# Expert tail and final sums: the third accumulator ends early and loads during the experts, buffers laid out anew, two batches' last sums on GpSimd, revised pacing of sends and of the first scaling

A Trainium2 kernel in raw Bass, reviewed for correctness before it was run.

## The reference

~~~python
import numpy as np
import jax
import jax.numpy as jnp
def _softmax(x, axis=-1):
    return jax.nn.softmax(x, axis=axis)
def _gelu(x):
    return jax.nn.gelu(x, approximate=True)
def _silu(x):
    return jax.nn.silu(x)
def _sigmoid(x):
    return jax.nn.sigmoid(x)
def _layernorm(x, axis=-1, eps=1e-05):
    m = jnp.mean(x, axis=axis, keepdims=True)
    v = jnp.var(x, axis=axis, keepdims=True)
    return (x - m) / jnp.sqrt(v + eps)
def _scatter_add(tgt, idx, src, axis=0):
    return tgt.at[idx].add(src)
def _segment_sum(src, seg, n):
    return jax.ops.segment_sum(src, seg, n)
kernel_name = 'mk_adaln_d1_jaxref_r4_25defa'
def setup_inputs(seed: int=0):
    np.random.seed(seed)
    _w = jnp.asarray
    def _L0_attn_setup():
        import jax, jax.numpy as jnp
        import numpy as np
        B, S, D = (2, 512, 256)
        H = 16
        HD = D // H
        WINDOW = 128
        SCALE = HD ** (-0.5)
        def _local_mask(seq_len):
            idx = jnp.arange(seq_len)
            band = jnp.abs(idx[:, None] - idx[None, :]) <= WINDOW // 2
            return jnp.where(band, 0.0, -jnp.inf).astype(jnp.float32)
        key = jax.random.key(seed)
        ks = jax.random.split(key, 5)
        x = jax.random.normal(ks[0], (B, S, D), dtype=jnp.float32)
        w_qkv = jax.random.normal(ks[1], (D, 3 * D), dtype=jnp.float32) * D ** (-0.5)
        b_qkv = jax.random.normal(ks[2], (3 * D,), dtype=jnp.float32) * 0.02
        w_out = jax.random.normal(ks[3], (D, D), dtype=jnp.float32) * D ** (-0.5)
        b_out = jax.random.normal(ks[4], (D,), dtype=jnp.float32) * 0.02
        return {'x': x, 'w_qkv': w_qkv, 'b_qkv': b_qkv, 'w_out': w_out, 'b_out': b_out}
    _L0_attn_in = _L0_attn_setup()
    def _L0_ffn_setup():
        import jax, jax.numpy as jnp
        import numpy as np
        B, S, H, I = (2, 512, 256, 128)
        E, K, G, TG = (64, 8, 8, 4)
        SCALE = 2.5
        CAP = 256
        key = jax.random.key(seed)
        ks = jax.random.split(key, 6)
        hidden_states = jax.random.normal(ks[0], (B, S, H), jnp.float32)
        gate_w = jax.random.normal(ks[1], (E, H), jnp.float32) * 0.02
        gate_bias = jax.random.normal(ks[2], (E,), jnp.float32) * 0.02
        w_gate = jax.random.normal(ks[3], (E, H, I), jnp.float32) * (1.0 / np.sqrt(H))
        w_up = jax.random.normal(ks[4], (E, H, I), jnp.float32) * (1.0 / np.sqrt(H))
        w_down = jax.random.normal(ks[5], (E, I, H), jnp.float32) * (1.0 / np.sqrt(I))
        return {'hidden_states': hidden_states, 'gate_w': gate_w, 'gate_bias': gate_bias, 'w_gate': w_gate, 'w_up': w_up, 'w_down': w_down}
    _L0_ffn_in = _L0_ffn_setup()
    _L0_c = _w((lambda *s: np.random.randn(*s).astype(np.float32) * 0.05)(8, 256))
    _L0_wmod = _w((lambda *s: np.random.randn(*s).astype(np.float32) * 0.05)(256, 6 * 256) * 256 ** (-0.5))
    _d = {'L0_attn_x': _L0_attn_in['x'], 'L0_attn_w_qkv': _L0_attn_in['w_qkv'], 'L0_attn_b_qkv': _L0_attn_in['b_qkv'], 'L0_attn_w_out': _L0_attn_in['w_out'], 'L0_attn_b_out': _L0_attn_in['b_out'], 'L0_ffn_gate_w': _L0_ffn_in['gate_w'], 'L0_ffn_gate_bias': _L0_ffn_in['gate_bias'], 'L0_ffn_w_gate': _L0_ffn_in['w_gate'], 'L0_ffn_w_up': _L0_ffn_in['w_up'], 'L0_ffn_w_down': _L0_ffn_in['w_down'], 'L0_c': _L0_c, 'L0_wmod': _L0_wmod}
    _x0 = _d['L0_attn_x']
    _d['L0_attn_x'] = jax.random.normal(jax.random.fold_in(jax.random.key(seed), 1), (8, 512, 256), dtype=_x0.dtype)
    del _x0
    return _d
def reference(L0_attn_x, L0_attn_w_qkv, L0_attn_b_qkv, L0_attn_w_out, L0_attn_b_out, L0_ffn_gate_w, L0_ffn_gate_bias, L0_ffn_w_gate, L0_ffn_w_up, L0_ffn_w_down, L0_c, L0_wmod):
    def _L0_attn_ref(x, w_qkv, b_qkv, w_out, b_out):
        import jax, jax.numpy as jnp
        import numpy as np
        B, S, D = (2, 512, 256)
        H = 16
        HD = D // H
        WINDOW = 128
        SCALE = HD ** (-0.5)
        def _local_mask(seq_len):
            idx = jnp.arange(seq_len)
            band = jnp.abs(idx[:, None] - idx[None, :]) <= WINDOW // 2
            return jnp.where(band, 0.0, -jnp.inf).astype(jnp.float32)
        b, s, _ = x.shape
        qkv = x @ w_qkv + b_qkv
        qkv = qkv.reshape(b, s, 3, H, HD).transpose(2, 0, 3, 1, 4)
        q, k, v = (qkv[0], qkv[1], qkv[2])
        mask = _local_mask(s)
        scores = jnp.einsum('bhqd,bhkd->bhqk', q, k) * SCALE + mask
        attn = jax.nn.softmax(scores, axis=-1)
        out = jnp.einsum('bhqk,bhkd->bhqd', attn, v)
        out = out.transpose(0, 2, 1, 3).reshape(b, s, D)
        return out @ w_out + b_out
    def _L0_ffn_ref(hidden_states, gate_w, gate_bias, w_gate, w_up, w_down):
        import jax, jax.numpy as jnp
        import numpy as np
        B, S, H, I = (2, 512, 256, 128)
        E, K, G, TG = (64, 8, 8, 4)
        SCALE = 2.5
        CAP = 256
        b, s, h = hidden_states.shape
        x = hidden_states.reshape(-1, h)
        n = x.shape[0]
        logits = x.astype(jnp.float32) @ gate_w.astype(jnp.float32).T
        scores = jax.nn.sigmoid(logits)
        sfc = scores + gate_bias[None, :]
        group_scores = jax.lax.top_k(sfc.reshape(n, G, E // G), 2)[0].sum(-1)
        gidx = jax.lax.top_k(group_scores, TG)[1]
        gmask = jnp.zeros((n, G), bool).at[jnp.arange(n)[:, None], gidx].set(True)
        smask = jnp.repeat(gmask, E // G, axis=1)
        tmp = jnp.where(smask, sfc, -jnp.inf)
        topk_idx = jax.lax.top_k(tmp, K)[1]
        topk_w = jnp.take_along_axis(scores, topk_idx, axis=1)
        topk_w = topk_w / (topk_w.sum(-1, keepdims=True) + 1e-20)
        topk_w = topk_w * SCALE
        e = topk_idx.reshape(-1)
        token = jnp.repeat(jnp.arange(n), K)
        oh = jax.nn.one_hot(e, E, dtype=jnp.int32)
        pos = jnp.take_along_axis(jnp.cumsum(oh, 0) - 1, e[:, None], 1)[:, 0]
        valid = pos < CAP
        pos_c = jnp.where(valid, pos, CAP)
        buf = jnp.zeros((E, CAP + 1, h), x.dtype).at[e, pos_c].set(x[token])[:, :CAP]
        g = jnp.einsum('ech,ehi->eci', buf, w_gate)
        u = jnp.einsum('ech,ehi->eci', buf, w_up)
        y = jnp.einsum('eci,eih->ech', jax.nn.silu(g) * u, w_down)
        y_slots = y[e, jnp.minimum(pos, CAP - 1)]
        w_slot = topk_w.reshape(-1) * valid.astype(topk_w.dtype)
        out = jnp.zeros((n, h), jnp.float32).at[token].add(y_slots * w_slot[:, None])
        return out.reshape(b, s, h)
    x = L0_attn_x
    mod = (_silu(L0_c) @ L0_wmod).reshape(L0_c.shape[0], 6, 1, -1)
    sa, ca, ga, sb, cb, gb = (mod[:, 0], mod[:, 1], mod[:, 2], mod[:, 3], mod[:, 4], mod[:, 5])
    ga = (2 * (ga >= 0) - 1) * jnp.maximum(jnp.abs(ga), 0.25)
    gb = (2 * (gb >= 0) - 1) * jnp.maximum(jnp.abs(gb), 0.25)
    h = _layernorm(x, axis=-1) * (1 + ca) + sa
    x = x + ga * _L0_attn_ref(h, L0_attn_w_qkv, L0_attn_b_qkv, L0_attn_w_out, L0_attn_b_out)
    h = _layernorm(x, axis=-1) * (1 + cb) + sb
    x = x + gb * _L0_ffn_ref(h, L0_ffn_gate_w, L0_ffn_gate_bias, L0_ffn_w_gate, L0_ffn_w_up, L0_ffn_w_down)
    return x
_drawn_inputs = setup_inputs
def setup_inputs(seed=0):
    import zlib
    import numpy as np
    out = dict(_drawn_inputs(seed))
    spreads = {}
    factors = {'L0_attn_b_qkv': 4.962, 'L0_attn_b_out': 5.555}
    for name, (base, spread) in spreads.items():
        noise = np.random.default_rng([zlib.crc32(name.encode()), seed]).standard_normal(out[name].shape)
        drawn = base * np.exp(spread * noise) if base else spread * noise
        out[name] = jnp.asarray(drawn.astype(out[name].dtype))
    for name, factor in factors.items():
        out[name] = (out[name] * factor).astype(out[name].dtype)
    return out
~~~

## The kernel before

This version passed the check below.

Parts that the change does not touch are left out, as marked.

~~~python
from contextlib import ExitStack
import concourse.bass as bass
from concourse import mybir
F32 = mybir.dt.float32
BF16 = mybir.dt.bfloat16
F16 = mybir.dt.float16
I32 = mybir.dt.int32
I16 = mybir.dt.int16
U32 = mybir.dt.uint32
ALU = mybir.AluOpType
ACT = mybir.ActivationFunctionType
AX_X = mybir.AxisListType.X
P = 128
B, S, D = 8, 512, 256
H, HD, BAND = 16, 16, 64
E, K, G, TG = 64, 8, 8, 4
CAP, I = 256, 128
N = B * S
T = S // P
C = D // P
U = T + 1
KW = S + 2 * BAND
QUADS, HQ = H // 4, 4
SLOTS = QUADS * U
EG = E // G
SCALE = float(HD) ** -0.5
EPS = 1e-5
ROUTE_SCALE = 2.5
HW = D + E + 4
IDCOL = D + E
SLOTROWS = E * CAP
BEHIND = float(1 << 19)
NEG = -1e30
TAKEN = -3e38
LIMIT = -1e37
TINY = 2.0 ** -126
PAIRS = [(0, 0), (0, 1), (1, 0), (1, 1), (0, 2), (2, 0)]
MROW = len(PAIRS) * HD
KROWS = MROW + 2
NPT = 8
TURN = (0, 2, 1, 3)
PER = dict(
# ... lines 43 to 48 left out
AT = dict(
# ... lines 50 to 64 left out
BEHIND_IT = dict(
# ... lines 66 to 80 left out
LAST_BUT_ONE = dict(
# ... lines 82 to 96 left out
LAST_BUT_TWO = dict(
# ... lines 98 to 112 left out
SECOND = dict(
# ... lines 114 to 149 left out
SENDS = sends_from(22, (1, 2, 2, 2, 1, 2, 1, 2, 2, 1, 2, 2, 2, 1, 2, 1, 2, 2, 1, 1))
SENDS_OF = [SENDS] * B
# ... lines 152 to 160 left out
HALVES = (slice(0, T // 2), slice(T // 2, T))
ROUTE_PARTS = [0, 3, 7, 11, 14, 16, 18, 19, 23, 27, 28, 32, 33]
# ... lines 163 to 167 left out
def build(nc, x, w_qkv, b_qkv, w_out, b_out, gate_w, gate_bias, w_gate, w_up, w_down, c, wmod, out):
    with ExitStack() as ctx:
        sems = {name: ctx.enter_context(nc.semaphore("s_" + name)) for name in PER}
        def sem(name):
            return ctx.enter_context(nc.semaphore(name))
        def ps(name, n=512):
            return ctx.enter_context(nc.psum_tensor(name, [P, n], F32))
        def dram(name, shape, dt=F32):
            return nc.dram_tensor(name, shape, dt, kind="Internal").ap()
# ... lines 177 to 219 left out
        def sbt(stack, name, shape, dt=F32):
            return stack.enter_context(nc.sbuf_tensor(name, shape, dt))
        ident = sbt(ctx, "ident", [P, P])
        ACCROWS = N + CAP
        ZCOLS = ACCROWS * D // B // P // 2
# ... lines 225 to 232 left out
        slots_d = dram("slots_d", [SLOTROWS, HW])
        acc_d = [dram(f"acc_d{i}", [ACCROWS, D]) for i in range(3)]
        att = ExitStack()
        sb = lambda name, shape, dt=F32: sbt(att, name, shape, dt)
# ... lines 237 to 273 left out
        MT = sb("MT", [32, P], BF16)
        PT = [sb(f"PT{i}", [P, 2, 2 * P]) for i in range(NPT)]
# ... lines 276 to 287 left out
        nmean2 = sb("nmean2", [P, T])
        H2 = [sb(f"H2_{i}", [P, T, HW]) for i in range(2)]
        dest = [sb(f"dest{i}", [P, T, K], U32) for i in range(2)]
        blank = sb("blank", [P, 2, 4, HW])
        key = sb("key", [P, T, E])
        near = sb("near", [P, T, K])
# ... lines 294 to 315 left out
        moe = ExitStack()
        sb = lambda name, shape, dt=F32: sbt(moe, name, shape, dt)
        NW, NX, NY = 36, 12, 6
        WEIGHTS_BEHIND = 19
        sb("beyond_parameters", [P, 7656])
        wgu, wd = [], []
        for i in range(NW):
            wgu.append(sb(f"wgu{i}", [P, 2, C, I]))
            wd.append(sb(f"wd{i}", [P, D]))
        xg = [sb(f"xg{i}", [P, 2, HW]) for i in range(NX)]
        xgT = [sb(f"xgT{i}", [P, C, CAP]) for i in range(2)]
        sg = [sb(f"sg{i}", [P, CAP]) for i in range(2)]
        hm = [sb(f"hm{i}", [P, CAP]) for i in range(2)]
        ys = [sb(f"ys{i}", [P, 2, D]) for i in range(NY)]
        moe.close()
        end = ExitStack()
        sb = lambda name, shape, dt=F32: sbt(end, name, shape, dt)
        fg = sb("fg", [P, B, D])
        sb("beyond_the_start", [P, 7656 - B * D])
        NF = 8
        f2 = [sb(f"f2_{i}", [P, T, D]) for i in range(B)]
        fa = [sb(f"fa{i}", [P, 2, T, D]) for i in range(NF)]
        end.close()
        eng_moe = dict(
            w_ld=[sem(f"weights_loaded{i}") for i in range(NW)],
            x_ld=[sem(f"slots_loaded{i}") for i in range(NX)],
            y_st=[sem(f"rows_added{i}") for i in range(NY)],
            xTp=sem("rows_turned"), xTc=sem("first_features_kept"), xTd=sem("second_features_kept"), gp=sem("gate_up_made"),
            sg=sem("silu_done"),
            hm=sem("hidden_done"), yp=sem("expert_out_made"), yc=sem("expert_out_scaled"),
            f2_ld=sem("third_sums_loaded"),
            f_ld=[sem(f"sums_loaded{i}") for i in range(NF)], fsum=sem("last_sums"),
            f_st=sem("out_stored"),
        )
        mo = eng_moe
        ACC = [e % 3 if e < 54 else e % 2 for e in range(E)]
        NCONST = 26
        NSET = 4
        BLANKS = 32
        BLANK_AT = {0: [0, 0, 1, 1, 2, 2, 3, 4, 5, 14, 15, 16, 17, 18], 1: [0, 1, 2, 3, 4, 5, 6, 7, 8, 13, 14, 15]}
        BLANKS_FIRST = BLANKS - sum(len(v) for v in BLANK_AT.values())
        FILLS = {3: [0, 1], 4: [2, 3], 0: [4, 5], 1: [6, 7], 2: []}
        LATE = dict(onT=(bA, bST[0]), op=(bST[1], bO), h2T=(bA, bST[0]), lg=(bC, bS[0]), cnt=(bT, bS[1]))
        LATE_ROUTE = PER["route"] - 2 * (T // 2)
        empty_rows = slots_d.rearrange("(h p q e) c -> h q p (e c)", h=2, p=P, e=4)
        def blank_rows(eng, n):
            h, q = divmod(n, BLANKS // 2)
            eng.dma_start(empty_rows[h, q], blank[:, h].rearrange("p e c -> p (e c)")).then_inc(s_blank_st, 16)
        FIRST = (bS[0], bS[1], bST[0], bST[1])
        def sub_no(bt, j, k):
            return (4 * (j // 2) + 2 * k + j % 2 if bt.b <= 1 else 2 * j + k) + 1
        def stage(bt, j):
            return bC if bt.b == 1 and j % 2 else bA
        def load_side(eng, bt, half, which):
            heads = slice(half * H // 2, (half + 1) * H // 2)
            rows = slice(half * P, (half + 1) * P)
            stack, lo = ((Qs, 0), (Ks, BAND))[which]
            for n, pair in enumerate(PAIRS):
                src = parts_d[bt.par][which, pair[which], rows, :].rearrange("(h d) s -> d h s", d=HD)
                eng.dma_start(stack[bt.par][n:MROW:len(PAIRS), heads, lo:lo + S], src
                              ).then_inc(sems[("qk_ld", "qk_ld1")[half]], 16)
        def rows_added(eng, e):
            eng.wait_ge(mo["y_st"][e % NY], 32 * (e // NY + 1))
        block = ctx.enter_context(nc.Block())
        def key_cols(t):
# ... lines 381 to 390 left out
        def _(sp):
            bc = lambda ap, n: ap.rearrange("(o d) -> o d", o=1).to_broadcast([P, n])
            sp.dma_start(cin, c[:, :]).then_inc(s_cin, 16)
            sp.dma_start(xt[:], x[0].rearrange("(t p) d -> p t d", p=P)).then_inc(x_ld[0], 16)
# ... lines 395 to 410 left out
            for i in range(2):
                sp.dma_start(Ks[i][MROW:KROWS, :, :].rearrange("a h (r n) -> a (h r) n", n=P),
                             onesb[0:2, :].unsqueeze(1).to_broadcast([2, H * KW // P, P])).then_inc(s_ones, 16)
            def zero_acc(bt):
                i = slice(bt.b, bt.b + 1)
                if bt.b == 0:
                    sp.dma_start(acc_d[0][N:ACCROWS, :].rearrange("(p r) d -> p (r d)", p=P), zero[:, 0:CAP * D // P]
                                 ).then_inc(s_zero, 16)
                for k in range(1, 3):
                    for h in range(2):
                        dst = acc_d[k].rearrange("r d -> (r d)").rearrange("(b h p n) -> b h p n", b=B, h=2, p=P)[i, h]
                        sp.dma_start(dst.rearrange("o p n -> p (o n)"), zero[:]).then_inc(s_zero, 16)
            def load_w(e, n):
# ... lines 424 to 430 left out
            def load_c(bt):
                after(sp, "h2", bt, 0)
                after(sp, "xs", bt, 0)
                i = bass.ds(bt.b, 1) if not isinstance(bt.b, int) else slice(bt.b, bt.b + 1)
                sp.dma_start(xc[:], x[i].rearrange("o (t p) d -> p (o t) d", p=P)).then_inc(sems["c_ld"], 16)
                sp.dma_start(mr[:], mod_d[i, 0:4, :].rearrange("o k d -> o (k d)").to_broadcast([P, 4 * D])
                             ).then_inc(sems["c_ld"], 16)
            def store_parts(bt, j):
# ... lines 439 to 454 left out
            def body(prev, now, nxt):
                for slot in range(SLOTS):
                    g, u = divmod(slot, U)
                    for bt, _ in steps("load_x", now, slot):
                        load_x(bt)
# ... lines 460 to 467 left out
                    for bt, k in steps("stack", now, slot):
                        after(sp, "exp", now, 2 * slot)
                        load_stack(bt, k)
                    for _ in at("zero", slot):
# ... lines 472 to 476 left out
            def early_w(now, slot):
                if slot == 1:
                    after(sp, "pv", now, 0)
                    after(sp, "vp", Batch(now.b + 1, 0, 0), 0)
                    for j in range(4):
                        parts_stored(sp, now.b, j)
                after(sp, "exp", now, 2 * slot)
                load_w(slice(slot - 1, slot), slot - 1)
            def store_x1(bt):
                after(sp, "xs", bt, 1)
                sp.dma_start(acc_d[0][bt.b * S:(bt.b + 1) * S, :].rearrange("(t p) d -> p t d", p=P), x1[:]
                             ).then_inc(sems["x1_st"], 16)
            def store_mod():
                sp.wait_ge(s_v0, 10)
                sp.dma_start(mod_d[:, 0:5:4, :], gates[:, 0, :, :]).then_inc(s_mod_st, 16)
                sp.dma_start(mod_d[:, 3, :], sil[:, 2, :]).then_inc(s_mod_st, 16)
                sp.dma_start(mod_d[:, 1:3, :], gates[:, 1, :, :]).then_inc(s_mod_st, 16)
            first = batch(0)
            for j in range(4):
                store_parts(first, j)
                if j == 1:
                    load_stack(first, 0, range(1))
            load_stack(first, 1)
            batches(body)
            last = batch(B - 1)
            load_c(last)
            rows = slots_d.rearrange("(h p e) c -> p h e c", h=2, p=P)
            def load_f2(b):
                rows_added(sp, max(e for e in range(E) if ACC[e] == 2) + b)
                for t in range(T):
                    sp.dma_start(f2[b][:, t, :], acc_d[2][b * S:(b + 1) * S, :].rearrange("(p t) d -> p t d", p=P)[:, t, :]
                                 ).then_inc(mo["f2_ld"], 16)
            def load_slots(e):
                if e >= NX:
                    rows_added(sp, e - NX)
                sp.dma_start(xg[e % NX][:], rows[:, :, e, :]).then_inc(mo["x_ld"][e % NX], 16)
            after(sp, "pv", batch(B), 0)
            for n in range(WEIGHTS_BEHIND, NW):
                load_w(slice(n, n + 1), n)
            store_x1(last)
            for i in range(2):
                sp.wait_ge(sent[i], 16 * T * K * B // 2)
            for e in range(NX):
                load_slots(e)
            for e in range(E):
                if NX <= e + 8 < E:
                    load_slots(e + 8)
                if e + NW < E:
                    sp.wait_ge(mo["yp"], e + 1)
                    load_w(slice(e + NW, e + NW + 1), e)
            for b in range(B):
                load_f2(b)
            sp.dma_start(fg[:], mod_d[:, 4, :].unsqueeze(0).to_broadcast([P, B, D])).then_inc(s_fg, 16)
            for e in range(E - NY, E):
                rows_added(sp, e)
            def load_f(i, n):
                for k in range(2):
                    sp.dma_start(fa[n][:, k], acc_d[k][0:N, :].rearrange("(b p t) d -> b p t d", b=B, p=P)[i]
                                 .rearrange("o p t d -> p (o t) d")).then_inc(mo["f_ld"][n], 16)
            def store_f(i, n):
                sp.dma_start(out[i].rearrange("o (p t) d -> p (o t) d", p=P), fa[n][:, 0]).then_inc(mo["f_st"], 16)
            for b in range(B):
                if b >= NF:
                    sp.wait_ge(mo["f_st"], 16 * (b - NF + 1))
                load_f(slice(b, b + 1), b % NF)
                if b >= NF - 1:
                    sp.wait_ge(mo["fsum"], 3 * (b - NF + 2))
                    store_f(slice(b - NF + 1, b - NF + 2), (b + 1) % NF)
            for b in range(B - NF + 1, B):
                sp.wait_ge(mo["fsum"], 3 * (b + 1))
                store_f(slice(b, b + 1), b % NF)
            sp.wait_ge(mo["f_st"], 16 * B)
        @block.gpsimd
        def _(pool):
            gp = nc.gpsimd
            n = [0]
            last_slot = pool.to_reg(SLOTROWS - 1)
            last_acc = pool.to_reg(ACCROWS - 1)
            def const(ins):
                ins.then_inc(s_const, 1)
                n[0] += 1
                pool.wait_ge(s_const, n[0])
            const(gp.memset(half_c[:], -0.5))
            const(gp.memset(ident[:], 0.0))
            const(gp.affine_select(out=ident[:], in_=ident[:], compare_op=ALU.not_equal, fill=1.0, base=0,
                                   pattern=[[-1, P]], channel_multiplier=1))
            const(gp.tensor_copy(identb[:], ident[:]))
            const(gp.tensor_scalar(minus[:, 0, :], ident[:], -1.0 / SCALE, None, ALU.mult))
            const(gp.tensor_scalar(minus[:, 1, :], ident[:], -1.0, None, ALU.mult))
            pool.wait_ge(s_blank, 1)
            gp.iota(blank[:, :, :, IDCOL].bitcast(I32), pattern=[[P, 2], [0, 4]], base=N, channel_multiplier=1).then_inc(s_blank, 1)
            def a_rstd(bt):
                after(pool, "aggr", bt, T)
                after(pool, "xn", bt, 0)
                gp.tensor_scalar(ve[:], mv[:, :, 1], EPS, None, ALU.add).then_inc(sems["rstd"], 1)
                after(pool, "rstd", bt, 1)
                gp.tensor_tensor(rs[:], ve[:], half_c[:], ALU.pow).then_inc(sems["rstd"], 1)
# ... lines 574 to 580 left out
            def c_rstd(bt, half):
                ts = HALVES[half]
                after(pool, "aggr2", bt, ts.stop)
                after(pool, "xn2", bt, 0)
                gp.tensor_scalar(ve2[:, ts], mv2[:, ts, 1], EPS, None, ALU.add).then_inc(sems["rstd2"], 1)
                after(pool, "rstd2", bt, 4 * half + 1)
                gp.tensor_tensor(rs2[:, ts], ve2[:, ts], half_c[:, ts], ALU.pow).then_inc(sems["rstd2"], 1)
# ... lines 588 to 590 left out
            def send(bt, i):
                if bt.b == B - 1 and i % (T // 2 * K) == 0:
                    half = i // (T // 2 * K)
                    after(pool, "key", bt, 2 * half + 2)
                    after(pool, "idc", bt, half + 1)
                    after(pool, "route", bt, LATE_ROUTE * (half + 1))
                    after(pool, "h2", bt, 2 * half + 2)
                elif i == 0:
                    pool.wait_ge(s_blank_st, 16 * BLANKS)
                    after(pool, "key", bt, 2)
                    after(pool, "idc", bt, 1)
                    after(pool, "route", bt, PER["route"])
                    after(pool, "h2", bt, 4)
                t, k = divmod(i, K)
                pool.indirect_dma_start(
                    out=slots_d[:, :], in_=H2[bt.par][:, t, :], in_offset=None,
                    out_offset=bass.IndirectOffsetOnAxis(ap=dest[bt.par][:, t, k:k + 1], axis=0),
                    bounds_check=last_slot, oob_is_err=False).then_inc(sent[bt.par], 16)
            def send_some(bt, rows, now, slot):
                for n, i in enumerate(rows):
                    if n == 0:
                        after(pool, "exp", now, 2 * slot)
                    else:
                        after(pool, "pv", now, 2 * slot)
                    send(bt, i)
            def body(prev, now, nxt):
                for slot in range(SLOTS):
                    g, u = divmod(slot, U)
                    for bt, _ in steps("a_rstd", now, slot):
                        a_rstd(bt)
                    for bt, _ in steps("wrap", now, slot):
                        wrap(bt)
                    for bt, half in behind("c_rstd", now, slot):
                        c_rstd(bt, half)
                    for bt, rows in sends(now, slot):
                        send_some(bt, rows, now, slot)
            a_rstd(batch(0))
            const(gp.memset(onesb[:], 1.0))
            const(gp.memset(ones64[:], float(E)))
            const(gp.affine_select(out=before[:], in_=ones64[:], compare_op=ALU.is_gt, fill=0.0, base=0,
                                   pattern=[[1, P]], channel_multiplier=-1))
            const(gp.memset(mask[:], 0.0))
# ... lines 633 to 649 left out
            for i in range(2):
                const(gp.memset(H2[i][:, :, IDCOL + 1:HW], 0.0))
            assert n[0] == NCONST
            wrap(batch(0))
# ... lines 654 to 656 left out
            for bt, _ in ((batch(b), 0) for b in range(B - 3, B - 2)):
                for i in range(sum(n for s, n in SENDS_OF[bt.b].items() if s < 2 * SLOTS), T * K):
                    send(bt, i)
            sent_before = sum(n for s, n in SENDS_OF[B - 2].items() if s < SLOTS)
            for i in range(sent_before, sent_before + 8):
                send(pre, i)
# ... lines 663 to 670 left out
            def scatter(e):
                begins = ACC[e] > 0 and ACC.index(ACC[e]) == e
                for h in range(2):
                    pool.wait_ge(mo["yc"], 2 * e + h + 1)
                    if begins:
                        pool.indirect_dma_start(
                            out=acc_d[ACC[e]][:, :], in_=ys[e % NY][:, h, :], in_offset=None,
                            out_offset=bass.IndirectOffsetOnAxis(ap=xg[e % NX][:, h, IDCOL:IDCOL + 1].bitcast(U32), axis=0),
                            bounds_check=last_acc, oob_is_err=True).then_inc(mo["y_st"][e % NY], 16)
                        continue
                    pool.indirect_dma_start(
                        out=acc_d[ACC[e]][:, :], in_=ys[e % NY][:, h, :], in_offset=None,
                        out_offset=bass.IndirectOffsetOnAxis(ap=xg[e % NX][:, h, IDCOL:IDCOL + 1].bitcast(U32), axis=0),
                        bounds_check=last_acc, oob_is_err=True, compute_op=ALU.add).then_inc(mo["y_st"][e % NY], 16)
            after(pool, "x1_st", Batch(B, 0, 0), 0)
            pool.wait_ge(s_zero, 16 * (4 * B + 1))
            for e in range(E):
                same = [f for f in range(e) if ACC[f] == ACC[e]]
                if same:
                    rows_added(pool, same[-1])
                scatter(e)
        @block.scalar
        def _(act):
            sc_ = nc.scalar
            act.wait_ge(s_cin, 16)
            sc_.activation(sil[:, 0, :], cin, ACT.Exp, scale=-1.0).then_inc(s_a0, 1)
            def a_norm(bt):
                after(act, "rstd", bt, 4)
                after(act, "hTp", bt, 0)
                for t in range(T):
                    sc_.activation(xn[:, t, :], xt[:, t, :], ACT.Identity, scale=rs[:, t:t + 1], bias=nmean[:, t:t + 1]
                                   ).then_inc(sems["xn"], 1)
            def a_hT(bt, k, bank=bA):
                after(act, "hTp", bt, k + 1)
                after(act, "mcol", bt, 1)
                after(act, "vp", bt, 0)
                sc_.activation(hT[:, k, BAND:BAND + S], bank[:, :], ACT.Identity, scale=mcol[:, 2 + k:3 + k],
                               bias=mcol[:, k:k + 1]).then_inc(sems["hT"], 1)
            def a_part(bt, j, k, bank=bA):
                if k == 0:
# ... lines 711 to 717 left out
            def a_v(bt, j):
                after(act, "vp", bt, j + 1)
                if bt.b >= 2:
                    after(act, "pv", Batch(bt.b - 1, 0, 0), 0)
                sc_.activation(Va[bt.par][:, 2 * j:2 * j + 2, :, 0:HD], bA[:, :].rearrange("p (u h d) -> p u h d", u=2, d=HD),
                               ACT.Copy).then_inc(sems["v"], 1)
            def exps(bt, g, u, p):
                m = 10 * g + 2 * u + p
                after(act, "STp", bt, m + 1)
                after(act, "pv", bt, m - NPT + 1)
                w = P if u in (0, U - 1) else 2 * P
                src = bST[m % 2][:, 0:2 * w].rearrange("p (h q) -> p h q", h=2)
                sc_.activation(PT[m % NPT][:, :, 0:w], src, ACT.Exp).then_inc(sems["exp"], 1)
            def take_mT(bt, g):
                after(act, "mTp", bt, g + 1)
# ... lines 733 to 737 left out
            def take_oT(bt, g):
                after(act, "pv", bt, 10 * g + 10)
                after(act, "oTp", bt, g)
                sc_.activation(OTs[:], bO[:, :], ACT.Copy).then_inc(sems["oTs"], 1)
# ... lines 742 to 763 left out
            def body(prev, now, nxt):
                for slot in range(SLOTS):
                    g, u = divmod(slot, U)
                    for i, s in enumerate(BLANK_AT.get(now.b, [])):
                        if s == slot:
                            store_blank(BLANKS_FIRST + sum(len(v) for b, v in BLANK_AT.items() if b < now.b) + i)
                    exps(now, g, u, 0)
                    exps(now, g, u, 1)
# ... lines 772 to 828 left out
            def take_x(e):
                act.wait_ge(mo["xTp"], 2 * e + 1)
                need(act, mo["gp"], e - 1)
                sc_.activation(xgT[e % 2][:, 0, :], bS[e % 2][:, 0:CAP], ACT.Copy).then_inc(mo["xTc"], 1)
            def silu(e):
                act.wait_ge(mo["gp"], e + 1)
                need(act, mo["hm"], e - 1)
                sc_.activation(sg[e % 2][:], bST[e % 2][:, 0:CAP], ACT.Silu).then_inc(mo["sg"], 1)
            def scale_y(e):
                act.wait_ge(mo["yp"], e + 1)
                if e >= NY:
                    rows_added(act, e - NY)
                yb = bO if e % 2 == 0 else bT
                for h in range(2):
                    sc_.activation(ys[e % NY][:, h, :], yb[:, h * D:(h + 1) * D], ACT.Copy,
                                   scale=xg[e % NX][:, h, D + e:D + e + 1]).then_inc(mo["yc"], 1)
            take_x(0)
            for e in range(E):
                silu(e)
                if e < E - 1:
                    take_x(e + 1)
                if e > 0:
                    scale_y(e - 1)
            scale_y(E - 1)
        @block.tensor
        def _(pe):
            mm = nc.tensor.matmul
            pe.wait_ge(s_const, 3)
            pe.wait_ge(s_v0, 3)
            for k in range(C):
                nc.tensor.transpose(bA[:, k * B:(k + 1) * B], sil[:, 2, k * P:(k + 1) * P], ident[0:B, 0:B]
                                    ).then_inc(s_pe0, 1)
            pe.wait_ge(s_v0, 4)
            pe.wait_ge(s_wm1, 16)
            for n in range(4):
                col = (n // 2) * D + (n % 2) * P
                for k in range(C):
                    last = mm(bT[:, n * B:(n + 1) * B], wm[:, k, col:col + P], silT[:, k, :], start=(k == 0), stop=(k == C - 1))
            last.then_inc(s_pe0, 1)
            def turn_gw():
# ... lines 869 to 871 left out
            def gate_sums():
                pe.wait_ge(s_wm2, 16)
                for n, bank in enumerate(bST):
                    for q, col in enumerate(((2, 5), (3, 4))[n]):
                        for k in range(C):
                            last = mm(bank[0:B, q * D:(q + 1) * D], silT[:, k, :], wm[:, k, col * D:(col + 1) * D],
# ... lines 878 to 911 left out
            def a_v(bt, j):
# ... lines 913 to 916 left out
                if j == 1:
                    after(pe, "wrapped", bt, 1)
                for i, u in enumerate(range(2 * j + 1, 2 * j + 3)):
                    for k in range(C):
                        last = mm(bA[:, i * D:(i + 1) * D], hT[:, k, u * P:(u + 1) * P], wqkv[:, k, 2 * D:3 * D],
                                  start=(k == 0), stop=(k == C - 1))
                last.then_inc(sems["vp"], 1)
            def fills(bt, g, ks):
# ... lines 925 to 931 left out
                for n in ks:
                    t, pr = divmod(n, 2)
                    after(pe, "smax", bt, 2 * (8 * g + n - 1))
                    lo, hi = key_cols(t)
# ... lines 936 to 944 left out
            def qrange(u):
                return max(u - 1, 0) * P, min(u + 1, T) * P
            def scoresT(bt, g, u, p):
                if u == 0 and p == 0:
# ... lines 949 to 961 left out
            def values(bt, g, u, p):
# ... lines 963 to 970 left out
                for i in range(2):
                    j = 2 * p + i
                    last = mm(bO[32 * j:32 * j + 32, lo:hi], Va[bt.par][rows, tile_of(u), HQ * g + j, :],
                              PT[m % NPT][rows, i, 0:hi - lo], start=(u == 0), stop=(u == U - 1),
                              skip_group_check=True)
                last.then_inc(sems["pv"], 1)
            def turn_o(bt, g):
                after(pe, "oTs", bt, g + 1)
# ... lines 979 to 1153 left out
            def turn_x(e):
                par = e % 2
                pe.wait_ge(mo["x_ld"][e % NX], 16 * (e // NX + 1))
                if e == 1:
                    after(pe, "key", batch(B - 1), 4)
# ... lines 1159 to 1165 left out
            def expert(e):
                par = e % 2
                pe.wait_ge(mo["xTc"], e + 1)
                pe.wait_ge(mo["xTd"], e + 1)
                pe.wait_ge(mo["w_ld"][e % NW], 48 * (e // NW + 1))
                need(pe, mo["hm"], e - 1)
                for a in range(2):
# ... lines 1173 to 1176 left out
            def expert_out(e):
# ... lines 1178 to 1181 left out
                for h in range(2):
                    last = mm(yb[:, h * D:(h + 1) * D], hm[par][:, h * P:(h + 1) * P], wd[e % NW][:], start=True, stop=True)
                last.then_inc(mo["yp"], 1)
            turn_x(0)
            for e in range(E):
# ... lines 1187 to 1195 left out
        def _(dve):
# ... lines 1197 to 1235 left out
            def norm_o(bt, g):
# ... lines 1237 to 1243 left out
                v.tensor_tensor(on[:, :, g * 64:(g + 1) * 64].rearrange("p t (h d) -> p t h d", d=HD), src[:, :, :, 0:HD],
                                rec[:, :, :].unsqueeze(3).to_broadcast([P, T, HQ, HD]), ALU.mult).then_inc(sems["on"], 1)
            def c_x1(bt, n, bank=bC):
                after(dve, "op", bt, n + 1)
# ... lines 1248 to 1251 left out
                v.tensor_tensor(dst, bank[:, :].rearrange("p (t d) -> p t d", t=2),
                                mr[:, 0, :].unsqueeze(1).to_broadcast([P, 2, D]), ALU.mult).then_inc(sems["t1"], 1)
                after(dve, "t1", bt, n + 1)
                v.tensor_tensor(dst, dst, xc[:, 2 * n:2 * n + 2, :], ALU.add).then_inc(sems["x1"], 1)
            def c_stats(bt, half):
                ts = range(2 * half, 2 * half + 2)
# ... lines 1258 to 1264 left out
            def c_norm(bt, half):
# ... lines 1266 to 1268 left out
                for k in range(2):
                    if k == 1:
                        after(dve, "h2", bt, 2 * half + 1)
                    v.tensor_tensor(rows, rows, mr[:, 2 - k, :].unsqueeze(1).to_broadcast([P, T // 2, D]),
                                    (ALU.mult, ALU.add)[k]).then_inc(sems["h2"], 1)
            def c_xs(bt):
                after(dve, "xn2", bt, T)
                v.tensor_tensor(x1[:], x1[:], mr[:, 3, :].unsqueeze(1).to_broadcast([P, T, D]), ALU.mult
                                ).then_inc(sems["xs"], 1)
            def out_bias(part):
                if part == 0:
                    dve.wait_ge(s_par, 16 * 5)
                    v.tensor_copy(bvw, bvc[:].unsqueeze(2).to_broadcast([P, C, P])).then_inc(s_bo, 1)
                elif part == 1:
                    dve.wait_ge(s_pe0, 7)
                    v.tensor_tensor(bo[:], bo[:], bC[:, 0:D], ALU.add).then_inc(s_bo, 1)
                    dve.wait_ge(s_bo, 2)
                    v.tensor_copy(selb[:], bo[:]).then_inc(s_bo, 1)
# ... lines 1287 to 1365 left out
            def late_key(bt, h):
# ... lines 1367 to 1373 left out
                for t in range(T)[ts]:
                    v.max(near[:, t, :], key[:, t, :]).then_inc(sems["near"], 1)
                after(dve, "near", bt, 2 * h + 2)
                v.tensor_scalar(dest[bt.par][:, ts], near[:, ts], -1.0, BEHIND, ALU.mult, ALU.add).then_inc(sems["key"], 1)
            def c_route(bt, part):
                done = [ROUTE_PARTS[part]]
# ... lines 1380 to 1449 left out
            def e_key(bt):
# ... lines 1451 to 1455 left out
                for t in range(T):
                    v.max(near[:, t, :], key[:, t, :]).then_inc(sems["near"], 1)
                after(dve, "near", bt, T)
                v.tensor_scalar(dest[bt.par][:], near[:], -1.0, BEHIND, ALU.mult, ALU.add).then_inc(sems["key"], 1)
            gg = gates[:, 0].rearrange("b k d -> b (k d)")
            sgn = sil[:, 0:2, :].rearrange("b k d -> b (k d)")
            def mod_gates(part):
                if part == 0:
                    dve.wait_ge(s_pe0, 6)
                    v.tensor_copy(gates[:, 1, 0, :], bST[1][0:B, 0:D]).then_inc(s_v1, 1)
                    v.tensor_scalar(gates[:, 1, 1, :], bST[1][0:B, D:2 * D], 1.0, None, ALU.add).then_inc(s_v1, 1)
                    v.tensor_copy(gg, bST[0][0:B, :]).then_inc(s_v1, 1)
                elif part == 1:
                    dve.wait_ge(s_v1, 3)
                    v.tensor_scalar(sgn, gg, 0.0, 2.0, ALU.is_ge, ALU.mult).then_inc(s_v1, 1)
                    dve.wait_ge(s_v1, 4)
                    v.scalar_tensor_tensor(gg, gg, -1.0, gg, ALU.mult, ALU.max).then_inc(s_v1, 1)
                    v.tensor_scalar(sgn, sgn, 1.0, None, ALU.subtract).then_inc(s_v1, 1)
                else:
                    dve.wait_ge(s_v1, 6)
                    v.tensor_scalar(gg, gg, 0.25, None, ALU.max).then_inc(s_v1, 1)
                    dve.wait_ge(s_v1, 7)
                    v.tensor_tensor(gg, gg, sgn, ALU.mult).then_inc(s_v0, 1)
                    dve.wait_ge(s_v0, 9)
                    v.reciprocal(sil[:, 2, :], gates[:, 0, 1, :]).then_inc(s_v0, 1)
            def body(prev, now, nxt):
                for slot in range(SLOTS):
                    g, u = divmod(slot, U)
                    ahead = ahead_of(now, nxt, g, u)
                    ks = FILLS[u] if ahead[0] else []
# ... lines 1486 to 1517 left out
            dve.wait_ge(s_a0, 1)
            v.tensor_scalar(sil[:, 1, :], sil[:, 0, :], 1.0, None, ALU.add).then_inc(s_v0, 1)
            dve.wait_ge(s_v0, 1)
            v.reciprocal(sil[:, 0, :], sil[:, 1, :]).then_inc(s_v0, 1)
# ... lines 1522 to 1528 left out
            v.tensor_copy(modT[:, :, 0:2], cols[:, :, 0:2]).then_inc(s_v0, 1)
            v.tensor_scalar(modT[:, :, 2:4], cols[:, :, 2:4], 1.0, None, ALU.add).then_inc(s_v0, 1)
            dve.wait_ge(s_wq, 32)
            v.tensor_scalar(bqk[:, 0:2], bqk[:, 0:2], SCALE, None, ALU.mult).then_inc(s_v0, 1)
# ... lines 1533 to 1556 left out
            late_key(last, 1)
            c_xs(last)
            def take_x(e):
                dve.wait_ge(mo["xTp"], 2 * e + 2)
                need(dve, mo["gp"], e - 1)
                bank = bA if e % 2 == 0 else bC
                v.tensor_copy(xgT[e % 2][:, 1, :], bank[:, 0:CAP]).then_inc(mo["xTd"], 1)
            def hidden(e):
                dve.wait_ge(mo["sg"], e + 1)
                need(dve, mo["yp"], e - 1)
                v.tensor_tensor(hm[e % 2][:], bST[e % 2][:, CAP:2 * CAP], sg[e % 2][:], ALU.mult).then_inc(mo["hm"], 1)
            take_x(0)
            for e in range(E):
                if e < E - 1:
                    take_x(e + 1)
                hidden(e)
            dve.wait_ge(s_fg, 16)
            dve.wait_ge(mo["f2_ld"], 16 * B * T)
            for b in range(B):
                a = fa[b % NF]
                dve.wait_ge(mo["f_ld"][b % NF], 32 * (b // NF + 1))
                v.tensor_tensor(a[:, 0], a[:, 0], a[:, 1], ALU.add).then_inc(mo["fsum"], 1)
                dve.wait_ge(mo["fsum"], 3 * b + 1)
                v.tensor_tensor(a[:, 0], a[:, 0], f2[b][:], ALU.add).then_inc(mo["fsum"], 1)
                dve.wait_ge(mo["fsum"], 3 * b + 2)
                v.tensor_tensor(a[:, 0], a[:, 0], fg[:, b, :].unsqueeze(1).to_broadcast([P, T, D]), ALU.mult
                                ).then_inc(mo["fsum"], 1)
_INS = ["L0_attn_x", "L0_attn_w_qkv", "L0_attn_b_qkv", "L0_attn_w_out", "L0_attn_b_out", "L0_ffn_gate_w",
        "L0_ffn_gate_bias", "L0_ffn_w_gate", "L0_ffn_w_up", "L0_ffn_w_down", "L0_c", "L0_wmod"]
def kernel(**inputs):
    import numpy as np
    import concourse.bacc as bacc
    from concourse.bass_utils import run_bass_kernel_spmd
    nc = bacc.Bacc("TRN2", target_bir_lowering=False, num_devices=1)
    arrays, args = {}, []
    for name in _INS:
        a = np.ascontiguousarray(inputs[name])
        arrays[name + "_dram"] = a
        args.append(nc.dram_tensor(name + "_dram", a.shape, mybir.dt.from_np(a.dtype), kind="ExternalInput").ap())
    out = nc.dram_tensor("out_dram", (B, S, D), F32, kind="ExternalOutput").ap()
    build(nc, *args, out)
    r = run_bass_kernel_spmd(nc, [arrays], core_ids=[0])
    return r.results[0]["out_dram"]
~~~

## The change

The change shortens the tail after the last expert. Only experts below 27 use the third accumulator, so its sums and the gate rows can be read back while later experts run, into SBUF that the expert buffers do not occupy. The final sums of batches 1 and 4 go to GpSimd while VectorE does the other six, with a semaphore for each engine. The first expert's output is scaled one step earlier, and the routed-row sends during attention are paced by the exponentials alone.

~~~diff
--- before.py
+++ after.py
@@ -330,12 +330,14 @@
         moe.close()
         end = ExitStack()
         sb = lambda name, shape, dt=F32: sbt(end, name, shape, dt)
         fg = sb("fg", [P, B, D])
-        sb("beyond_the_start", [P, 7656 - B * D])
+        f2 = [sb(f"f2_{i}", [P, T, D]) for i in range(B // 2)]
+        sb("beyond_the_start", [P, 7656 - B * D - B // 2 * T * D])
         NF = 8
-        f2 = [sb(f"f2_{i}", [P, T, D]) for i in range(B)]
         fa = [sb(f"fa{i}", [P, 2, T, D]) for i in range(NF)]
+        sb("beside_experts", [P, NW * 3 * D - NF * 2 * T * D + NX * 2 * HW + 2 * C * CAP + 4 * CAP + NY * 2 * D])
+        f2 += [sb(f"f2_{i}", [P, T, D]) for i in range(B // 2, B)]
         end.close()
         eng_moe = dict(
             w_ld=[sem(f"weights_loaded{i}") for i in range(NW)],
             x_ld=[sem(f"slots_loaded{i}") for i in range(NX)],
@@ -343,13 +345,15 @@
             xTp=sem("rows_turned"), xTc=sem("first_features_kept"), xTd=sem("second_features_kept"), gp=sem("gate_up_made"),
             sg=sem("silu_done"),
             hm=sem("hidden_done"), yp=sem("expert_out_made"), yc=sem("expert_out_scaled"),
             f2_ld=sem("third_sums_loaded"),
-            f_ld=[sem(f"sums_loaded{i}") for i in range(NF)], fsum=sem("last_sums"),
+            f_ld=[sem(f"sums_loaded{i}") for i in range(NF)], fsum=sem("last_sums"), psum=sem("last_sums_by_gpsimd"),
             f_st=sem("out_stored"),
         )
         mo = eng_moe
-        ACC = [e % 3 if e < 54 else e % 2 for e in range(E)]
+        THIRD_ENDS = 27
+        POOL_SUMS = (1, 4)
+        ACC = [e % 3 if e < THIRD_ENDS else e % 2 for e in range(E)]
         NCONST = 26
         NSET = 4
         BLANKS = 32
         BLANK_AT = {0: [0, 0, 1, 1, 2, 2, 3, 4, 5, 14, 15, 16, 17, 18], 1: [0, 1, 2, 3, 4, 5, 6, 7, 8, 13, 14, 15]}
@@ -500,13 +504,12 @@
             batches(body)
             last = batch(B - 1)
             load_c(last)
             rows = slots_d.rearrange("(h p e) c -> p h e c", h=2, p=P)
-            def load_f2(b):
-                rows_added(sp, max(e for e in range(E) if ACC[e] == 2) + b)
-                for t in range(T):
-                    sp.dma_start(f2[b][:, t, :], acc_d[2][b * S:(b + 1) * S, :].rearrange("(p t) d -> p t d", p=P)[:, t, :]
-                                 ).then_inc(mo["f2_ld"], 16)
+            def load_f2(b, t):
+                rows_added(sp, max(e for e in range(E) if ACC[e] == 2))
+                sp.dma_start(f2[b][:, t, :], acc_d[2][b * S:(b + 1) * S, :].rearrange("(p t) d -> p t d", p=P)[:, t, :]
+                             ).then_inc(mo["f2_ld"], 16)
             def load_slots(e):
                 if e >= NX:
                     rows_added(sp, e - NX)
                 sp.dma_start(xg[e % NX][:], rows[:, :, e, :]).then_inc(mo["x_ld"][e % NX], 16)
@@ -523,11 +526,14 @@
                     load_slots(e + 8)
                 if e + NW < E:
                     sp.wait_ge(mo["yp"], e + 1)
                     load_w(slice(e + NW, e + NW + 1), e)
-            for b in range(B):
-                load_f2(b)
-            sp.dma_start(fg[:], mod_d[:, 4, :].unsqueeze(0).to_broadcast([P, B, D])).then_inc(s_fg, 16)
+                if THIRD_ENDS <= e < THIRD_ENDS + B * T:
+                    sp.wait_ge(mo["yp"], e + 1)
+                    load_f2(*divmod(e - THIRD_ENDS, T))
+                if e == THIRD_ENDS + B * T:
+                    sp.wait_ge(mo["yp"], e + 1)
+                    sp.dma_start(fg[:], mod_d[:, 4, :].unsqueeze(0).to_broadcast([P, B, D])).then_inc(s_fg, 16)
             for e in range(E - NY, E):
                 rows_added(sp, e)
             def load_f(i, n):
                 for k in range(2):
@@ -535,17 +541,12 @@
                                  .rearrange("o p t d -> p (o t) d")).then_inc(mo["f_ld"][n], 16)
             def store_f(i, n):
                 sp.dma_start(out[i].rearrange("o (p t) d -> p (o t) d", p=P), fa[n][:, 0]).then_inc(mo["f_st"], 16)
             for b in range(B):
-                if b >= NF:
-                    sp.wait_ge(mo["f_st"], 16 * (b - NF + 1))
-                load_f(slice(b, b + 1), b % NF)
-                if b >= NF - 1:
-                    sp.wait_ge(mo["fsum"], 3 * (b - NF + 2))
-                    store_f(slice(b - NF + 1, b - NF + 2), (b + 1) % NF)
-            for b in range(B - NF + 1, B):
-                sp.wait_ge(mo["fsum"], 3 * (b + 1))
-                store_f(slice(b, b + 1), b % NF)
+                load_f(slice(b, b + 1), b)
+            for b in range(B):
+                sp.wait_ge(mo["psum" if b in POOL_SUMS else "fsum"], 3 * sum((i in POOL_SUMS) == (b in POOL_SUMS) for i in range(b + 1)))
+                store_f(slice(b, b + 1), b)
             sp.wait_ge(mo["f_st"], 16 * B)
         @block.gpsimd
         def _(pool):
             gp = nc.gpsimd
@@ -607,12 +608,9 @@
                     out_offset=bass.IndirectOffsetOnAxis(ap=dest[bt.par][:, t, k:k + 1], axis=0),
                     bounds_check=last_slot, oob_is_err=False).then_inc(sent[bt.par], 16)
             def send_some(bt, rows, now, slot):
                 for n, i in enumerate(rows):
-                    if n == 0:
-                        after(pool, "exp", now, 2 * slot)
-                    else:
-                        after(pool, "pv", now, 2 * slot)
+                    after(pool, "exp", now, 2 * slot + min(n, 1))
                     send(bt, i)
             def body(prev, now, nxt):
                 for slot in range(SLOTS):
                     g, u = divmod(slot, U)
@@ -688,8 +686,19 @@
                 same = [f for f in range(e) if ACC[f] == ACC[e]]
                 if same:
                     rows_added(pool, same[-1])
                 scatter(e)
+            pool.wait_ge(s_fg, 16)
+            pool.wait_ge(mo["f2_ld"], 16 * B * T)
+            for n, b in enumerate(POOL_SUMS):
+                pool.wait_ge(mo["f_ld"][b], 32)
+                a = fa[b]
+                gp.tensor_tensor(a[:, 0], a[:, 0], a[:, 1], ALU.add).then_inc(mo["psum"], 1)
+                pool.wait_ge(mo["psum"], 3 * n + 1)
+                gp.tensor_tensor(a[:, 0], a[:, 0], f2[b][:], ALU.add).then_inc(mo["psum"], 1)
+                pool.wait_ge(mo["psum"], 3 * n + 2)
+                gp.tensor_tensor(a[:, 0], a[:, 0], fg[:, b, :].unsqueeze(1).to_broadcast([P, T, D]), ALU.mult
+                                 ).then_inc(mo["psum"], 1)
         @block.scalar
         def _(act):
             sc_ = nc.scalar
             act.wait_ge(s_cin, 16)
@@ -846,9 +855,11 @@
             for e in range(E):
                 silu(e)
                 if e < E - 1:
                     take_x(e + 1)
-                if e > 0:
+                if e == 0:
+                    scale_y(0)
+                if e > 1:
                     scale_y(e - 1)
             scale_y(E - 1)
         @block.tensor
         def _(pe):
@@ -1571,17 +1582,21 @@
                     take_x(e + 1)
                 hidden(e)
             dve.wait_ge(s_fg, 16)
             dve.wait_ge(mo["f2_ld"], 16 * B * T)
+            n = 0
             for b in range(B):
-                a = fa[b % NF]
-                dve.wait_ge(mo["f_ld"][b % NF], 32 * (b // NF + 1))
+                if b in POOL_SUMS:
+                    continue
+                dve.wait_ge(mo["f_ld"][b], 32)
+                a = fa[b]
                 v.tensor_tensor(a[:, 0], a[:, 0], a[:, 1], ALU.add).then_inc(mo["fsum"], 1)
-                dve.wait_ge(mo["fsum"], 3 * b + 1)
+                dve.wait_ge(mo["fsum"], n + 1)
                 v.tensor_tensor(a[:, 0], a[:, 0], f2[b][:], ALU.add).then_inc(mo["fsum"], 1)
-                dve.wait_ge(mo["fsum"], 3 * b + 2)
+                dve.wait_ge(mo["fsum"], n + 2)
                 v.tensor_tensor(a[:, 0], a[:, 0], fg[:, b, :].unsqueeze(1).to_broadcast([P, T, D]), ALU.mult
                                 ).then_inc(mo["fsum"], 1)
+                n += 3
 _INS = ["L0_attn_x", "L0_attn_w_qkv", "L0_attn_b_qkv", "L0_attn_w_out", "L0_attn_b_out", "L0_ffn_gate_w",
         "L0_ffn_gate_bias", "L0_ffn_w_gate", "L0_ffn_w_up", "L0_ffn_w_down", "L0_c", "L0_wmod"]
 def kernel(**inputs):
     import numpy as np
~~~

## The check

The check is the build for the chip, then a run in the instruction-level simulator with its race detector on. The run must end, and the outputs must be finite and agree with the reference within bounds. The ways it can end:

A. it passes
B. a data race: two accesses to the same memory (SBUF, PSUM or DRAM) that nothing orders, a PSUM bank conflict among them
C. a semaphore race: a wait that different increments can meet, or an increment or clear that is not ordered with a wait and can change what the wait sees
D. deadlock or hang: instructions wait on each other for ever, whether the build finds the cycle, the simulator stops, or the run times out
E. NaN or inf turns up in an output or on the way
F. wrong values: finite, but they differ from the reference by more than the check allows
G. a read of memory that was never written or still holds another tile's data, or an access out of bounds
H. the build refuses the kernel: no space, an operand or instruction that the hardware rules do not allow, or a check of the builder such as low-precision accumulation
I. the chip stops the program with an error

## The review, before the run

**SBUF overlays, the greatest risk.** `f2` and `fg` now load while experts run, so they must miss every expert buffer.
- The experts begin after `beyond_parameters`, at column 7656. `fg` (2048) plus four `f2` (4096) is 6144, and the pad is 1512.
- `fa` takes 16384 columns. `beside_experts` is 27648 − 16384 + 7776 + 1024 + 1024 + 3072 = 24160.
- `f2[4]` therefore starts at 7656 + 16384 + 24160 = 48200. That is exactly where `ys` ends (27648 + 7776 + 1024 + 1024 + 3072 past 7656), so nothing overlaps.
- `fa` covers expert weights, but it loads only after `rows_added` for the last six experts.

**Space.** The top is now 52296 columns, 209184 bytes, plus `ident` (512 bytes). The Trainium skill's SBUF page gives about 208 KiB usable, 212992 bytes. If `zero` is permanent at 544 columns, the total is 211872 bytes. It fits narrowly, and some declarations are not shown.

**Attention leftovers under `f2` and `fg`.** The first load waits for `yp` ≥ 28 and for expert 26's rows.
- `yp` follows `hm`, `xTc` and `xTd`, so PE, ACT and DVE are past attention.
- Pool waits for `x1_st` and `s_zero` before scattering, and SP has already waited for `sent`. The DMAs out of the old tensors are finished.

**Third accumulator.** The last e with `ACC[e] == 2` is 26. Each scatter waits for the previous one of its accumulator, so expert 26 landing means all have landed.
- The wait is `y_st[2]` ≥ 160.
- Expert 32 shares that semaphore, but `scale_y(32)` waits for expert 26's rows, so its increments cannot stand in.
- Experts 27 and 28 chain to 25 and 24 correctly.

**SP loop.** `divmod(e - THIRD_ENDS, T)` over e = 27..58 gives all 32 pairs. `f2_ld` reaches 512, equal to `16 * B * T`. `fg` goes at e = 59. Waiting for `yp` e+1 cannot starve PE: slots for expert e were issued at iteration e − 8, and the last weight load is at e = 27.

**Final sums.**
- DVE has n = 0, 3, …, 15 and waits for n+1 and n+2. Each time, that equals every increment issued so far.
- Pool waits for 1, 2, 4 and 5.
- SP waits for `fsum` 3, `psum` 3, `fsum` 6 and 9, `psum` 6, `fsum` 12, 15 and 18. These are the correct totals.
- `NF` equals `B`, so no `fa` buffer is reused. `f_ld[b]` reaches 32 from two DMAs.
- Both engines wait for `s_fg` and `f2_ld`. All operands are SBUF fp32 with matching `(p t) d` layouts, so GpSimd touches no PSUM.

**Moved `scale_y(0)`.** ACT now runs silu 0, take 1, scale 0, silu 1. Every expert is still scaled once and in order, so the `yc` counts hold.
- A hang would need `expert_out(0)` to depend on silu(1) or take_x(2).
- `expert_out(0)` needs `hm` ≥ 1, which comes from silu 0. Even if PE runs `expert(1)` first, that needs only take 1, already issued.
- A PE order with `expert(2)` ahead of `expert_out(0)` would lock. The PE loop body is not shown.

**Send pacing.** The second send in a slot waits for `exp` at 2·slot+1, at most 39, within the 40 exponentials of a batch. ACT issues that exponential at the start of the slot, and Pool's other work for the slot comes before its sends, so no cycle appears. The row's real dependencies (`key`, `idc`, `route`, `h2`) are still waited for inside `send`. The dropped `pv` wait guarded none of its operands.

**Numerics.** Only the grouping of fp32 additions changes. No read lacks a prior write.

**Least trusted place:** the second half of `f2` above the expert buffers, for total SBUF space, then the hidden PE order around `expert_out(0)`.

Chances: A 0.81, B 0.05, C 0.02, D 0.04, E 0.01, F 0.02, G 0.01, H 0.04, I 0.00.

Forecast: A

## The result

The version passed the check. It also gave the right result on a Trainium2 chip.

## Which parts matter

Each of these was run through the same check:

- the change without its part at lines 504 to 529 (from `def load_f2(b):`) of the kernel before: passed the check
- the change without its part at lines 611 to 692 (from `if n == 0:`) of the kernel before: deadlocked ("DeadlockException: Deadlock detected! / simulate(): machine quiescent with 5 timeline(s) still parked — deadlock: /   core 0 I-13302: parked on SemWait { wait: SyncWait { sync_type: semaphore, id: 97, ant_name: Some("barrier_Pool_Activation_PE_DVE_SP_release"), wait_mode: sem_ge_imm, wait_value: Some(1), wait_reg: None }, receive_overhead_ns: 4 }")

## Why

The pass rests on four places.

**Buffers that load while experts run.** The expert buffers occupy columns 7656 to 48200: 27648 for weights, 7776 for `xg`, 1024 for `xgT`, 1024 for `sg` and `hm`, and 3072 for `ys`.
- `fg` and the first four `f2` end at 6144, below them. The line `sb("beside_experts", [P, NW * 3 * D - NF * 2 * T * D + NX * 2 * HW + 2 * C * CAP + 4 * CAP + NY * 2 * D])` pads 24160 columns after `fa`, so `f2[4]` starts at exactly 48200.
- Without its last term, `NY * 2 * D` per partition, `f2[4]` would start at 45128, on top of `ys` (not run). The old layout put `f2[0]` at 7656, on top of `wgu0`; early loading there would collide with weights in use (not run).
- `fa` does overlie weights, but it loads only after `for e in range(E - NY, E): rows_added(sp, e)`.

**The third accumulator is complete before it is read.** With `THIRD_ENDS = 27` its last expert is 26, and each scatter waits for the previous one on its accumulator.
- `load_f2` waits for `y_st[2]` to reach 160. Expert 32 shares that semaphore, but `scale_y(32)` first waits for expert 26's rows, so its increments cannot meet that wait early.
- The run without the part from `def load_f2(b):` puts the loads back after the expert loop and still passes. The new layout and the shorter third accumulator therefore hold with late loading too. The full version shows that early loading holds as well.

**The split of the final sums.** The store loop waits on `mo["psum" if b in POOL_SUMS else "fsum"]` for 3, 6, 9, 12, 15, 18 on `fsum` and 3, 6 on `psum`. VectorE makes 18 increments and GpSimd 6.
- The run without the part from `if n == 0:` also removes the GpSimd sums, and it deadlocks.
- In code order, SP stores batch 0, then waits for `psum` 3 before storing batch 1. Pool's stream now ends with its scatter loop, and VectorE skips batches 1 and 4 with `continue`. Nothing raises `psum`, so SP waits on increments that no engine makes, and the others cannot pass a barrier that includes SP.
- The tool prints only one of five parked waits, on `barrier_Pool_Activation_PE_DVE_SP_release`. That SP is the engine parked on `psum` follows from the code, not from that line.

**The order of `scale_y(0)`.** ACT runs silu 0, take 1, scale 0, silu 1. `scale_y(0)` needs `yp` 1, and that needs `hm` 1, from `hidden(0)`, which waits for silu 0 and follows VectorE's `take_x(1)`; in the code shown neither waits for silu 1. The guards `if e == 0` and `if e > 1` scale every expert once. Had the second stayed `e > 0`, expert 0 would be scaled twice and every later `yc` count would be off by two (not run). The pass shows that the PE order left out above does not lock.

**Not settled.** The send pacing was taken out only together with the GpSimd sums, so no run isolates it. The version before, which passed, used the old pacing, so the missing sums explain the deadlock better. The free space above column 52296 is not shown; the build accepted it. Whether the tail became shorter is not shown.

## On a chip

This version also gave the right result on a Trainium2 chip, so for that run nothing about its values stays open; one run does not cover other timings. The Trainium skill's GPSIMD engine page says program order does not order the eight cores across partitions; here the `psum` waits order the second and third GpSimd steps of a batch after the step before them in that batch. The SBUF page says a VectorE instruction with two SBUF inputs and a GpSimd instruction that reads SBUF block each other, so the gain from splitting the sums is open, and no timing is shown.

## The review in hindsight

The forecast was right. The deciding step was the column count that put the end of `ys` and the start of `f2[4]` both at 48200, together with the chain from expert 26's rows through `scale_y(32)` that makes the `y_st[2]` wait unambiguous. The list of SP waits against VectorE's 18 and GpSimd's 6 increments closed the tail. The deadlock of the run without the GpSimd sums agrees with that count: `psum` has no other source.

The review kept its doubt for the two things the excerpt could not show, total space and the PE order around `expert_out(0)`. For the latter it named an order that would lock, `expert(2)` ahead of `expert_out(0)`. The pass closes both. No real flaw stands out.

## What to carry to other kernels

When a load moves forward into a phase that is still running, compute the start and end column of every buffer live then, and check that the wait on a shared semaphore cannot be met by a later user's increments. When work is divided between engines with a semaphore each, count increments per engine against every wait of the consumer. A wait whose only producer is missing stops the whole kernel, and the tool may report it at a barrier far from the cause, as the run without the GpSimd sums did.
